# A change to a kernel

A Trainium2 kernel in raw Bass. Each change is traced through the code before it is run; then its result is given, and at the end why.

## The inputs

From the reference program:

~~~python
kernel_name = 'mk_decoder_preln_d1_seqx_r8_9f9217'
~~~

The reference program's inputs, by name, type and shape:

~~~text
x: float32 [128, 64, 128]
ctx_1024: float32 [128, 64, 128]
mask_Bx1xSxS2_bf0: bool [128, 1, 64, 64]
L0_attn_qkv_w: float32 [384, 128]
L0_attn_qkv_b: float32 [384]
L0_attn_out_w: float32 [128, 128]
L0_attn_out_b: float32 [128]
L0_xattn_wq_w: float32 [128, 128]
L0_xattn_wq_b: float32 [128]
L0_xattn_wk_w: float32 [128, 128]
L0_xattn_wk_b: float32 [128]
L0_xattn_wv_w: float32 [128, 128]
L0_xattn_wv_b: float32 [128]
L0_xattn_wo_w: float32 [128, 128]
L0_xattn_wo_b: float32 [128]
L0_xattn_ln_g: float32 [128]
L0_xattn_ln_b: float32 [128]
L0_ffn_centroids: float32 [8, 128]
L0_ffn_ln_g: float32 [8, 128]
L0_ffn_ln_b: float32 [8, 128]
L0_ffn_w1: float32 [8, 512, 128]
L0_ffn_b1: float32 [8, 512]
L0_ffn_w2: float32 [8, 128, 512]
L0_ffn_b2: float32 [8, 128]
~~~

## The kernel

This version passes the check below. Parts that the changes do not touch are left out, as marked.

~~~python
from contextlib import ExitStack
import numpy as np
import concourse.bass as bass
from concourse import mybir
FP32 = mybir.dt.float32
F32R = mybir.dt.float32r
BF16 = mybir.dt.bfloat16
I32 = mybir.dt.int32
U32 = mybir.dt.uint32
ALU = mybir.AluOpType
ACT = mybir.ActivationFunctionType
AX = mybir.AxisListType
P = 128
D = 128
H, HD = 16, 8
SQ = 64
J = 2
TG = J * P
E, F = 8, 512
FC = F // P
EPS = 1e-5
NEG = -1.0e30
RB = 12
# ... lines 24 to 28 left out
    def at(self, n, name):
        if isinstance(n, int):
            n = min(n, self.total - 1)
        return n * len(self.names) + (self.names.index(name) + 1)
    def done(self, name):
        assert self.names[self.next] == name, (self.names[self.next], name)
        self.next = (self.next + 1) % len(self.names)
        return self.sem, 1
# ... lines 37 to 42 left out
    def done(self, name):
        return self.piece[name].done(name)
# ... lines 45 to 49 left out
        self.par = c % 2
# ... lines 51 to 54 left out
class Block:
# ... lines 56 to 63 left out
    def on(self, k):
        return Block(self.c + k, self.it, self.step)
class Waits:
    passed = None
def wait_for(eng, sem, v, alone=False):
    if not isinstance(v, int):
        eng.wait_ge(sem, v)
        if alone or eng.engine in (mybir.EngineType.Pool, mybir.EngineType.SP):
            eng.sem_inc(Waits.passed, 1)
    elif v > 0:
        eng.wait_ge(sem, v)
def wait(eng, steps, n, name, alone=False):
    if isinstance(steps, Stage):
        steps = steps.piece[name]
    wait_for(eng, steps.sem, steps.at(n, name), alone)
def wait_dma(eng, sems, g, count=1):
    wait_for(eng, sems[g.par], (g.half + 1) * (16 * count))
def decoder_kernel(nc, x, ctx, mask, wself, wcross, bcol, brow, cent, w1t, lngb, b1c, w2t, b2r,
                   consts, negq, negk, padc, out):
    NB = x.shape[0]
    T = NB * SQ
    NT = T // P
# ... lines 86 to 92 stand in the diff
    c_rows = ctx.rearrange("b s d -> (b s) d")
    o_rows = out.rearrange("b s d -> (b s) d")
    m_rows = mask.rearrange("b o s k -> (b o s) k").rearrange("(t p) k -> p t k", p=P)
    rows = nc.dram_tensor("expert_rows", [E * CAP + P, ROW], FP32, kind="Internal").ap()
    es = ExitStack()
    with es:
# ... lines 99 to 116 left out
        orow = sb("orow", [P, 2 * D + 3 * E])
# ... lines 118 to 129 left out
        iota8 = cf[:, o:o + E]
# ... lines 131 to 135 left out
        blkno = cf[:, o:o + NBLK]
# ... lines 137 to 149 left out
        ones_b = sb("ones_b", [P, P], BF16)
        bkv = sb("bkv", [P, 2 * D], BF16)
        bo = sb("bo", [P, 2 * D + 3 * E], BF16)
# ... lines 153 to 157 left out
        mean_m = sb("mean_m", [P, P])
        bvx = sb("bvx", [P, P])
        w1 = sb("w1", [P, E, F])
        w2 = sb("w2", [P, E, FC, D])
        gb = sb("gb", [P, 2, E])
        b1 = sb("b1", [P, E, FC])
        b2 = sb("b2", [P, E, D])
# ... lines 165 to 168 left out
        xT = two("xT", [P, TG])
# ... lines 170 to 176 left out
        mt = two("mt", [P, J, 2, 4, 4], BF16)
        prob = two("prob", [P, 4, 512])
        ot = two("ot", [P, J, 8, 2, 16])
        rd = two("rd", [P, J, 8, 2])
        on = two("on", [P, J, 2, 8, HD])
# ... lines 182 to 185 left out
        x1 = two("x1", [P, J, D])
        xn1 = two("xn1", [P, J, D + 3 * E])
        xT1 = two("xT1", [P, TG])
        q2 = two("q2", [P, TG])
        kv2 = two("kv2", [P, J, 2, D])
        mt2 = two("mt2", [P, 2, J, SQ])
        av = two("av", [P, TG])
        y1 = two("y1", [P, J, D + 3 * E])
# ... lines 194 to 215 left out
        cnt = sb("cnt", [P, E])
        rk = two("rk", [P, J, E])
# ... lines 218 to 220 left out
        te = sb("te", [P, E], I32)
        nbf = sb("nbf", [P, E])
        full = sb("full", [P, E])
        upto = sb("upto", [P, E, E])
        below = sb("below", [P, E, E])
        cum1 = sb("cum1", [P, E])
        least = sb("least", [P, E])
        used = sb("used", [P, E + 1])
        step_e = sb("step_e", [P, E])
        skip_e = sb("skip_e", [P, E])
        over = sb("over", [P, E])
        row_k = sb("row_k", [P, NBLK])
        row_2 = sb("row_2", [P, NB2])
        used_0 = sb("used_0", [P, 1])
# ... lines 235 to 237 left out
        bex = sb("bex", [P, NBLK])
        bst = sb("bst", [P, NBLK])
        bti = sb("bti", [P, 2, NBLK], I32)
        pri = sb("pri", [P, E], I32)
# ... lines 242 to 248 left out
        hT = two("hT", [P, FC, P])
        yb = two("yb", [P, D])
        yo = [sb(f"yo{i}", [P, D]) for i in range(4)]
        quad = es.enter_context(nc.psum_tensor("quad", [P, 4, 512], FP32))
# ... lines 253 to 260 stand in the diff
        pe_s = stage_steps("pe_scores_for_max", "s0 s1 s2 s3 | m")
        pe_a = stage_steps("pe_attention", "s0 s1 s2 s3 | p0 | p1")
        pe_t = stage_steps("pe_cross", "cT | out | KV | xT | gram | Q2 | A | o2")
# ... lines 264 to 266 left out
        ac_a = stage_steps("act_exp", "e0 | e1")
        ac_t = stage_steps("act_cross", "cT | kv | n | xT | Q2 | A | s0 s1")
# ... lines 269 to 272 left out
        dv_a = stage_steps("dve_attention", "ot | rd | tr")
        dv_t = stage_steps("dve_cross", "x1 | b0 b1 a0 a1 | mt | y1")
        dv_r = stage_steps("dve_route", "w0 w1 | b0 b1 a0 a1 | ab | af | g | i0 i1 | f | o | al | rk | tot | pr | sl | si")
# ... lines 276 to 289 left out
        d_late = sem("dma_late_constants")
# ... lines 291 to 296 left out
        s_tab = sem("block_table")
# ... lines 298 to 303 left out
        s_pads = sem("pad_rows_known")
# ... lines 305 to 309 left out
        s_early = sem("early_block_table_chain")
# ... lines 311 to 316 left out
        def wait_b(eng, kind, n):
            wait(eng, ffn[kind], n, kind)
        def wait_rows(eng, b):
            wait_for(eng, d_rb[b.c % RB], (b.turn + 1) * 16)
        def wait_out(eng, b):
            wait_for(eng, d_o[b.c % 4], b.quarter * 16)
# ... lines 323 to 336 stand in the diff
        BANK = {
            "max_scores0": bank[0],
            "max_scores1": bank[1],
# ... lines 340 to 355 left out
            "cross_output": bank[4],
            "values_keys0": bank[5],
            "values_keys1": bank[6],
# ... lines 359 to 370 stand in the diff
        @block.sync
        def _(sp):
            i1 = 4 * SQ + D + P
            def late_loads(i):
# ... lines 375 to 407 left out
            def load_again(g):
                wait(sp, dv_t, g.n - 2, "x1")
# ... lines 410 to 412 left out
            def load_ctx(g):
                wait(sp, pe_t, g.n - 2, "cT")
                sp.dma_start(cin[g.par][:, :, :],
                             c_rows[bass.ds(g.n * TG, TG), :].rearrange("(j p) d -> p j d", j=J)
                             ).then_inc(d_c[g.par], 16)
            def one(g):
# ... lines 419 to 425 stand in the diff
                if b.c >= RB:
                    wait_out(sp, b.on(4 - RB))
                wait_b(sp, "dve_yo", b.n - RB)
                at = nc.sync.value_load(bti[0:1, 1, bass.ds(b.n, 1)], min_val=0, max_val=E * CAP)
                sp.dma_start(rb[b.c % RB][:, :], rows[bass.ds(at, P), :]).then_inc(d_rb[b.c % RB], 16)
# ... lines 431 to 443 stand in the diff
            sp.wait_ge(d_s[0], 16 * J * ((NG + 1) // 2))
            sp.wait_ge(d_s[1], 16 * J * (NG // 2))
            for c in range(NB1, NBLK):
# ... lines 447 to 450 left out
        def _(pe):
            mm, tr = nc.tensor.matmul, nc.tensor.transpose
# ... lines 453 to 457 left out
            BEFORE = {
# ... lines 459 to 481 left out
                "values_keys0": [(dv_t, "x1", -1), (dv_r, "tot", -4), (dv_t, "mt", -1)],
                "values_keys1": [(ac_t, "A", -2), (ac_t, "cT", 2), (ac_f, "xT", 2), (dv_t, "mt", -1)],
                "weighted": [(dv_f, "k2", 2), (ac_t, "kv", 0), (dv_a, "ot", -1)],
# ... lines 485 to 492 stand in the diff
                for stage, name, ahead in BEFORE[use] if g.n < FIRST or g.n >= NG - FIRST else BEFORE[use][:1]:
                    wait(pe, stage, g.n + ahead, name)
            def constants():
# ... lines 496 to 500 left out
                mm(to[:, 2 * D:2 * D + E], mean_m[:, :], cT, start=True, stop=True).then_inc(s_pe, 1)
# ... lines 502 to 525 left out
            def max_scores(g):
# ... lines 527 to 534 left out
                for j in range(J):
                    for b in range(2):
                        own = slice((2 * j + b) * SQ, (2 * j + b + 1) * SQ)
# ... lines 538 to 556 left out
            def scores(g):
# ... lines 558 to 562 left out
                for j in range(J):
                    for b in range(2):
                        own = slice((2 * j + b) * SQ, (2 * j + b + 1) * SQ)
                        for r_ in range(4):
                            strip = slice(32 * r_, 32 * r_ + 32)
# ... lines 568 to 598 left out
            def projected(g):
                first(pe, g, s_part, 1)
                if g.n == WHOLE:
# ... lines 602 to 615 stand in the diff
            def x1_turned(g):
                wait(pe, ac_t, g.n, "n")
                free(g, "x1_turned")
                if g.n == 0:
                    wait(pe, ac_t, CT, "cT")
# ... lines 621 to 623 left out
                last.then_inc(*pe_t.done("xT"))
# ... lines 625 to 640 left out
            def cross_queries(g):
                first(pe, g, s_part, 1)
                wait(pe, ac_t, g.n, "xT")
                free(g, "cross_queries")
                mm(BANK["cross_queries"][:, 0:TG], wc[:, 0, :], xT1[g.par][:, :], start=True, stop=True
                   ).then_inc(*pe_t.done("Q2"))
            def values_keys(g):
# ... lines 648 to 650 left out
                for j in range(J):
                    for c in range(2):
                        strip = slice(64 * c, 64 * c + 64)
# ... lines 654 to 659 left out
            def attended(g):
                wait(pe, dv_t, g.n, "mt")
                wait(pe, ac_t, g.n, "Q2")
                free(g, "attended")
                for j in range(J):
                    for b in range(2):
# ... lines 666 to 672 stand in the diff
                free(g, "cross_output")
                W = D + 3 * E
# ... lines 675 to 683 left out
                wait(pe, ac_t, g.n, "A")
                for j in range(J):
                    last = mm(BANK["cross_output"][:, j * W:j * W + D + E], av[g.par][:, j * P:(j + 1) * P], WOX,
                              start=False, stop=j == J - 1)
                last.then_inc(*pe_t.done("o2"))
# ... lines 689 to 695 stand in the diff
                   ohb[g.par][:, 0, :].unsqueeze(1).broadcast_to((P, 2, E)), start=False, stop=False)
                last = mm(bank_[:, 2 * E:3 * E], ones_b[:, :], ohb[g.par][:, 1, :], start=False, stop=True)
                last.then_inc(*pe_r.done("rank"))
            def one(g):
# ... lines 700 to 716 left out
            def expert(b):
                if b.c == NB1:
# ... lines 719 to 753 stand in the diff
                if 1 < c < NBLK:
                    hidden(Block(c))
                second(Block(c - 1), e1)
                if c < NBLK:
# ... lines 758 to 763 stand in the diff
            def masks():
                ac.wait_ge(d_rope, 32)
                cp(bvx[:, :], bc[:, 5:6].broadcast_to((P, P)))
# ... lines 767 to 812 left out
            def exp(g, h_):
                wait(ac, pe_a, g.n - 2, f"p{h_}")
                wait(ac, pe_a, g.n, f"s{2 * h_ + 1}")
                act(prob[g.par][:, 2 * h_:2 * h_ + 2, :], quad[:, 2 * h_:2 * h_ + 2, :], ACT.Exp
                    ).then_inc(*ac_a.done(f"e{h_}"))
# ... lines 818 to 830 left out
            def norm_x1(g):
# ... lines 832 to 838 left out
            def x1_turned(g):
                wait(ac, pe_t, g.n - 2, "o2")
                wait(ac, pe_t, g.n, "xT")
                if g.n == 0:
                    cp(wcx[:, 4 * D:4 * D + E], BANK["x1_turned"][:, TG:TG + E])
                cp(xT1[g.par][:, :], BANK["x1_turned"][:, 0:TG]).then_inc(*ac_t.done("xT"))
            def cross_queries(g):
                wait(ac, pe_t, g.n - 2, "A")
                wait(ac, pe_t, g.n, "Q2")
                act(q2[g.par][:, :], BANK["cross_queries"][:, 0:TG], ACT.Identity, bias=bc[:, 4:5]
                    ).then_inc(*ac_t.done("Q2"))
# ... lines 850 to 856 stand in the diff
                for j in range(J):
                    act(ysq[j][:, :], y1[g.par][:, j, 0:D], ACT.Square, accum_out=ss[g.par][:, j:j + 1]
                        ).then_inc(*ac_t.done(f"s{j}"))
            def token_ids(g):
                first(ac, g, s_pool, 2)
                first(ac, g, s_vec, 1)
                wait_dma(ac, d_s, g.back(2), J)
                cp(pay[g.par][:, :, C_ID].bitcast(I32), tok_i[:, g.n * J:(g.n + 1) * J]).then_inc(*ac_r.done("id"))
            def exp_affinity(g):
# ... lines 866 to 876 left out
            def relu(b, e):
# ... lines 878 to 883 left out
            def expert(b):
                if b.c == NB1:
                    ac.wait_ge(s_tab, 2)
                return nc.scalar.value_load(bti[0:1, 0, bass.ds(b.n, 1)], min_val=0, max_val=E - 1)
            def stage_w1(b, e):
                u = b.c % 2
                cp(w1b[u][:, :], w1[:, bass.ds(e, 1), :].rearrange("p e f -> p (e f)")
                   ).then_inc(*ffn["act_w1"].done("act_w1"))
            def base(b):
                q = b.c % RB
                wait_rows(ac, b)
                wait_b(ac, "dve_yo", b.n - RB)
                act(bs[q][:, :], rb[q][:, 0:D], ACT.Identity, scale=rb[q][:, C_R:C_R + 1],
                    bias=rb[q][:, C_C:C_C + 1]).then_inc(*ffn["act_base"].done("act_base"))
            def first_two(b):
                ac.wait_ge(d_late, 16 * N_LATE)
# ... lines 900 to 909 stand in the diff
                stage(g, 5, attended)
                stage(g, 3, exp, 0)
                stage(g, 3, exp, 1)
# ... lines 913 to 926 left out
            ac.dma_start(cf[:, i0:i1], consts[:, i0:i1]).then_inc(d_ident, 16)
            ac.dma_start(cf[:, 0:i0], consts[:, 0:i0]).then_inc(d_rope, 16)
# ... lines 929 to 939 stand in the diff
                base(b)
                if e2 is not None:
# ... lines 942 to 950 stand in the diff
            def stats(stage, g, src, dst, key, b, a):
                for j in range(J):
# ... lines 953 to 956 left out
            def identities():
# ... lines 958 to 969 left out
                for h_ in range(2):
                    at = slice(64 * h_, 64 * h_ + 64)
                    last = v.tensor_copy(ii[at, :, :], identf[at, at].unsqueeze(1).broadcast_to((64, 2, SQ)))
                last.then_inc(s_zero, 1)
            def picks():
                v.memset(pick[64:128, :, :, :], 0.0).then_inc(s_zero, 1)
                dv.wait_ge(s_zero, 5)
                for b in range(2):
                    at = slice(64 + 32 * b, 96 + 32 * b)
# ... lines 979 to 983 left out
                for c in range(2):
                    at = slice(64 * c, 64 * c + 64)
# ... lines 986 to 1085 left out
            def weighted_turned(g):
                wait(dv, po_a, g.n - 2, "n1")
                wait(dv, pe_a, g.n, "p1")
                v.transpose(ot[g.par][:, :, :, :, :].rearrange("p j x b t -> p (j x b t)"),
                            BANK["weighted"]).then_inc(*dv_a.done("ot"))
            def inverse(g):
                wait(dv, po_a, g.n - 2, "n1")
                wait(dv, dv_a, g.n, "ot")
                v.reciprocal(rd[g.par][:, :, :, :], ot[g.par][:, :, :, :, HD]).then_inc(*dv_a.done("rd"))
            def turned_back(g):
                wait(dv, pe_t, g.n - 2, "out")
                wait(dv, po_a, g.n, "n1")
                v.transpose(ont[g.par][:, :, :, :, :].rearrange("p j b a q -> p (j b a q)"),
                            on[g.par][:, :, :, :, :].rearrange("p j b x d -> p (j b x d)")
                            ).then_inc(*dv_a.done("tr"))
            def x1_sum(g):
                wait_dma(dv, d_xr, g)
# ... lines 1103 to 1109 stand in the diff
                wait(dv, dv_t, g.n, "x1")
                wait(dv, po_t, g.n - 2, "mr")
                stats(dv_t, g, lambda j: x1[g.par][:, j, :], lambda j: mv["T"][g.par][:, j, :], "T", "b", "a")
            def own_head(g):
                wait(dv, pe_t, g.n - 2, "A")
                wait(dv, pe_t, g.n, "gram")
                v.tensor_tensor(mt2[g.par][:, :, :, :],
                                side[:, 1:1 + 2, 0:J * SQ].rearrange("p b (j d) -> p b j d", d=SQ),
                                headmask64[:, :].unsqueeze(1).unsqueeze(1).broadcast_to((P, 2, J, SQ)), ALU.mult
                                ).then_inc(*dv_t.done("mt"))
            def y_sum(g):
# ... lines 1121 to 1130 left out
            def x2_sum(g):
# ... lines 1132 to 1138 left out
            def stats_x2(g):
                wait(dv, dv_r, g.n, "w1")
                stats(dv_r, g, lambda j: pay[g.par][:, j, 0:D], lambda j: pay[g.par][:, j, C_M:C_V + 1],
                      "R", "b", "a")
            def scaled_scores(g):
# ... lines 1144 to 1150 left out
            def affinities(g):
                wait(dv, dv_r, g.n, "ab")
                wait(dv, dv_r, g.n - 2, "i1")
                v.tensor_reduce(af[g.par][:, :, :], tm[g.par][:, :, :, :].rearrange("p j a e -> p j e a"), AX.X,
                                ALU.add).then_inc(*dv_r.done("af"))
            def largest(g):
                wait(dv, po_r, g.n - 2, "z")
                wait(dv, dv_r, g.n - 2, "i1")
                wait(dv, dv_r, g.n, "af")
                v.tensor_reduce(best[g.par][:, :], af[g.par][:, :, :], AX.X, ALU.max).then_inc(*dv_r.done("g"))
            def largest_at(g):
                wait(dv, dv_r, g.n - 2, "f")
                wait(dv, dv_r, g.n, "g")
                for j in range(J):
                    v.scalar_tensor_tensor(at8[g.par][:, j, :], af[g.par][:, j, :], best[g.par][:, j:j + 1],
                                           rank8[:, :], ALU.is_equal, ALU.mult).then_inc(*dv_r.done(f"i{j}"))
            def first_of_them(g):
                wait(dv, dv_r, g.n - 2, "o")
                wait(dv, dv_r, g.n, "i1")
                v.tensor_reduce(lead[g.par][:, :], at8[g.par][:, :, :], AX.X, ALU.max).then_inc(*dv_r.done("f"))
            def choose(g):
# ... lines 1172 to 1177 left out
            def rows_in(b):
# ... lines 1179 to 1181 left out
                v.tensor_scalar(xh[b.c % 2][:, :], rb[q][:, 0:D], rb[q][:, C_M:C_M + 1],
                                rb[q][:, C_A:C_A + 1], ALU.subtract, ALU.mult
                                ).then_inc(*ffn["dve_xh"].done("dve_xh"))
            def relu(b, e):
                u = b.c % 2
                wait_b(dv, "pe_h", b.n)
                for c in range(2, FC):
                    last = v.tensor_scalar(hT[u][:, c, :], HT[u][1][:, (c - 2) * P:(c - 1) * P],
                                           b1[:, bass.ds(e, 1), c], 0.0, ALU.add, ALU.max)
                last.then_inc(*ffn["dve_relu"].done("dve_relu"))
            def expert(b):
# ... lines 1193 to 1219 stand in the diff
                    dv.wait_ge(s_early, 1)
                    v.scalar_tensor_tensor(te[:, :], cnt[:, :], -float(P - 1), over[:, :], ALU.add, ALU.add
                                           ).then_inc(s_early, 1)
            def own_rank(g):
                wait(dv, dv_r, g.n, "rk")
                wait(dv, dv_r, g.n, "o")
                v.tensor_tensor(rk[g.par][:, :, :], rk[g.par][:, :, :], ohb[g.par][:, 0:J, :], ALU.mult
                                ).then_inc(*dv_r.done("pr"))
            def slots(g):
                wait(dv, dv_r, g.n, "pr")
                wait(dv, dv_r, g.n - 2, "si")
                v.tensor_reduce(slf[g.par][:, :], rk[g.par][:, :, :], AX.X, ALU.add).then_inc(*dv_r.done("sl"))
            def slot_numbers(g):
                wait(dv, dv_r, g.n, "sl")
                wait_dma(dv, d_s, g.back(2), J)
                v.tensor_scalar(sli[g.par][:, :], slf[g.par][:, :], 0.0, None, ALU.add).then_inc(*dv_r.done("si"))
            def one(g):
# ... lines 1237 to 1257 left out
                stage(g, 7, largest_at)
                stage(g, 2, partners)
                stage(g, 7, first_of_them)
# ... lines 1261 to 1316 stand in the diff
                if i == LOAD_AT + 4:
                    dv.wait_ge(d_late, 16 * N_LATE)
                    v.tensor_copy(padt[:, C_ID:C_ID + 1].bitcast(I32), padt[:, C_ID:C_ID + 1]).then_inc(s_padt, 1)
# ... lines 1320 to 1322 left out
                v.tensor_reduce(pen[:, :], mk[:, :, :], AX.X, ALU.max).then_inc(s_mask, 1)
                dv.wait_ge(s_mask, 1)
                v.tensor_scalar(pen[:, :], pen[:, :], -3.0e38, 1.0e38, ALU.mult, ALU.mult
# ... lines 1326 to 1332 stand in the diff
                if k == 0:
                    dv.wait_ge(s_early, 15)
                    v.tensor_tensor(ti[:, :], cnt[:, :], over[:, :], ALU.add).then_inc(s_chain, 1)
                if k == 1:
                    dv.wait_ge(s_chain, 1)
                    v.tensor_scalar(ti[:, :], ti[:, :], 7, None, ALU.logical_shift_right).then_inc(s_chain, 1)
                if k == 2:
                    dv.wait_ge(s_chain, 2)
                    v.tensor_tensor(nbf[:, :], ti[:, :], used[:, 0:E], ALU.subtract).then_inc(s_chain, 1)
# ... lines 1342 to 1357 left out
                if k == 7:
                    v.tensor_reduce(bex[:, NB1:NBLK], g2, AX.X, ALU.add)
                    dv.wait_ge(s_chain, 7)
                    v.tensor_reduce(bst[:, NB1:NBLK], n2, AX.X, ALU.add).then_inc(s_chain, 1)
                if k == 8:
                    dv.wait_ge(s_chain, 8)
                    v.tensor_tensor(bst[:, NB1:NBLK], bst[:, NB1:NBLK], row_2[:, :], ALU.add).then_inc(s_chain, 1)
                    v.tensor_scalar(bti[:, 0, NB1:NBLK], bex[:, NB1:NBLK], float(E - 1), None, ALU.min)
                if k == 9:
                    dv.wait_ge(s_chain, 9)
                    v.tensor_scalar(bti[:, 1, NB1:NBLK], bst[:, NB1:NBLK], float(E * CAP), None, ALU.min
                                    ).then_inc(s_tab, 1)
# ... lines 1370 to 1392 stand in the diff
                    e0 = expert(Block(c + 1))
        @block.gpsimd
        def _(po):
# ... lines 1396 to 1422 left out
            def divide(g):
# ... lines 1424 to 1430 left out
            def std_x1(g):
# ... lines 1432 to 1442 left out
            def offset_x1(g):
                first(po, g, d_bias, 16 * N_BIAS)
                wait(po, dv_t, g.n, "a1")
                wait(po, ac_t, g.n, "n")
                v.tensor_tensor(x1[g.par][:, :, :], x1[g.par][:, :, :],
                                LNB.unsqueeze(1).broadcast_to((P, J, D)), ALU.add).then_inc(*po_t.done("x1b"))
# ... lines 1449 to 1458 left out
            def gain(g):
                wait(po, dv_r, g.n - 2, "w1")
                wait(po, dv_t, g.n, "y1")
                v.tensor_tensor(yg[g.par][:, :, :], y1[g.par][:, :, 0:D], LNG.unsqueeze(1).broadcast_to((P, J, D)),
                                ALU.mult).then_inc(*po_t.done("zg"))
# ... lines 1464 to 1473 left out
            def row_scalars(g):
# ... lines 1475 to 1481 left out
            def scaled_affinity(g):
# ... lines 1483 to 1487 left out
            def scatter_rows(g):
# ... lines 1489 to 1496 left out
            def one(g):
# ... lines 1498 to 1510 left out
            v.memset(mean_m[:, :], 1.0 / D)
            for k in range(2):
# ... lines 1513 to 1519 stand in the diff
                v.indirect_dma_start(
# ... lines 1521 to 1527 stand in the diff
    p = np.arange(P)
    half = HD // 2
# ... lines 1530 to 1535 left out
    own = (p[:, None] // HD == p[None, :] // HD) / dk
# ... lines 1537 to 1587 left out
~~~

## The check

Each version is built for the chip and then run in the instruction-level simulator with its race detector on. The run must end, and the outputs must be finite and agree with the reference within bounds. A version can fail by a data race, a semaphore race, a deadlock, NaN or inf, wrong values, a read of memory that it has not written, or a refusal by the build. The simulator fills memory that was never written with NaN and refuses most reads of bytes that still belong to an earlier tile.

## Change 1, to the kernel above

~~~diff
--- before.py
+++ after.py
@@ -86,7 +86,7 @@
     NG = NT // J
     CAP = T + P
     NBLK = NT + E - 1
-    NB1, GT = 12, 12
+    NB1, GT = 32, 20
     NB2 = NBLK - NB1
     assert RB <= NB1 and NB1 * P <= GT * TG - E * (P - 1)
     x_rows = x.rearrange("b s d -> (b s) d")
@@ -253,8 +253,10 @@
         side = es.enter_context(nc.psum_tensor("side", [P, 4, 512], FP32))
         bank = [quad[:, i, :] for i in range(4)] + [side[:, i, :] for i in range(4)]
         M = bank[0:2]
-        XT, YB = bank[0:2], bank[4:6]
+        XT = bank[0:2]
         HT = [bank[2:4], bank[6:8]]
+        def YB(b):
+            return bank[5] if b.c < SHARED else bank[4 + b.c % 2]
         def stage_steps(name, pieces):
             return Stage(name, pieces, NG, sem)
         pe_f = stage_steps("pe_front", "xT | QK | V")
@@ -323,14 +325,12 @@
         block = es.enter_context(nc.Block())
         DEPTH = 8
         FIRST, TOTAL = DEPTH + 2, NG + DEPTH
-        QUIET = 6
+        SHARED = 20
         def stage(g, back, op, *args):
             if g.back(back).within(NG):
                 op(g.back(back), *args)
-        def rounds(eng, one, before_last=None, early=None):
-            for i in range(TOTAL):
-                if i >= NG + QUIET - 1 and before_last:
-                    before_last(i - (NG + QUIET - 1))
+        def rounds(one, count, early=None):
+            for i in range(count):
                 one(Group(i))
                 if early:
                     early(i)
@@ -359,12 +359,16 @@
             "weighted": bank[7],
             "values": bank[4],
         }
+        MOVED = {"ranks": NG - 4, "projected": NG - 1, "attended": NG - 2}
+        def at(use, g):
+            return bank[4] if use in MOVED and g.n >= MOVED[use] else BANK[use]
         N_CONST, N_BIAS, N_LATE, N_WEIGHTS = 3, 10, 4, 2 * E
         LOAD_AT, WEIGHTS_AT = 4, 10
         KV_READY, OUT_READY, WHOLE = 8, 9, 3
         CT = 2
         SETUP = bank[5]
-        EARLY_AT = NG + 4
+        EARLY_AT = NG - 4
+        PARTS = 6
         def first(eng, g, sem_, count):
             if g.n == 0:
                 eng.wait_ge(sem_, count)
@@ -419,7 +423,7 @@
                 stage(g, 2, load_ctx)
                 stage(g, 3, load_again)
                 stage(g, 0, load_x)
-            rounds(nc.sync, one, early=late_loads)
+            rounds(one, NG + 3, early=late_loads)
             sp.wait_ge(s_padt, 1)
             sp.dma_start(rows[E * CAP:E * CAP + P, :], padt[:, :]).then_inc(d_pad, 16)
             def fetch(b):
@@ -431,13 +435,13 @@
             sp.wait_ge(s_tab, 1)
             sp.wait_ge(d_s[0], 16 * J * ((GT + 1) // 2))
             sp.wait_ge(d_s[1], 16 * J * (GT // 2))
-            for c in range(RB):
+            for c in range(NB1 - 4):
                 fetch(Block(c))
             sp.wait_ge(s_pads, 1)
             for e in range(E):
                 at = nc.sync.value_load(pri[0:1, e:e + 1], min_val=0, max_val=(e + 1) * CAP - P)
                 sp.dma_start(rows[bass.ds(at, P), :], padt[:, :]).then_inc(d_pad, 16)
-            for c in range(RB, NB1):
+            for c in range(NB1 - 4, NB1):
                 fetch(Block(c))
             sp.wait_ge(d_pad, 16 * (E + 1))
             sp.wait_ge(s_tab, 2)
@@ -485,8 +489,27 @@
                 "values": [(dv_t, "y1", -4), (dv_s, "x", -2), (ac_t, "Q2", -4), (ac_t, "xT", -4),
                     (ac_f, "V1", -1)],
             }
+            DRAIN = {
+                ("x1_turned", -2): (dv_t, "y1", -3),
+                ("ranks", -4): (ac_t, "xT", -2),
+                ("cross_queries", -2): (dv_r, "tot", -4),
+                ("projected", -1): (ac_t, "Q2", -2),
+                ("attended", -2): (dv_t, "x1", -1),
+                ("cross_output", -2): (ac_t, "A", -2),
+                ("x1_turned", -1): (dv_t, "y1", -2),
+                ("cross_queries", -1): (ac_t, "xT", -1),
+                ("ranks", -3): (ac_t, "Q2", -1),
+                ("attended", -1): (dv_r, "tot", -3),
+                ("cross_output", -1): (ac_t, "A", -1),
+                ("ranks", -2): (dv_t, "y1", -1),
+                ("ranks", -1): (dv_r, "tot", -2),
+            }
             setup = {"bank": None}
             def free(g, use):
+                if (use, g.n - NG) in DRAIN:
+                    stage, name, n = DRAIN[use, g.n - NG]
+                    wait(pe, stage, NG + n, name)
+                    return
                 if setup["bank"] is not None and BANK[use] is setup["bank"]:
                     pe.wait_ge(s_part, 1)
                     setup["bank"] = None
@@ -602,14 +625,14 @@
                     pe.wait_ge(s_part, OUT_READY)
                 free(g, "projected")
                 if g.n < WHOLE:
-                    mm(BANK["projected"][:, 0:J * D], mean_m[:, :], orow[:, 0:D].unsqueeze(1).broadcast_to((P, J, D)),
+                    mm(at("projected", g)[:, 0:J * D], mean_m[:, :], orow[:, 0:D].unsqueeze(1).broadcast_to((P, J, D)),
                        start=True, stop=False)
                 else:
-                    mm(BANK["projected"][:, 0:J * D], ones_b[:, :], bo[:, 0:D].unsqueeze(1).broadcast_to((P, J, D)),
+                    mm(at("projected", g)[:, 0:J * D], ones_b[:, :], bo[:, 0:D].unsqueeze(1).broadcast_to((P, J, D)),
                        start=True, stop=False)
                 wait(pe, dv_a, g.n, "tr")
                 for j in range(J):
-                    last = mm(BANK["projected"][:, j * D:(j + 1) * D],
+                    last = mm(at("projected", g)[:, j * D:(j + 1) * D],
                               ont[g.par][:, j, :, :, :].rearrange("p b a q -> p (b a q)"), wop[:, :],
                               start=False, stop=j == J - 1)
                 last.then_inc(*pe_t.done("out"))
@@ -666,7 +689,7 @@
                         own = slice((2 * j + b) * SQ, (2 * j + b + 1) * SQ)
                         for c in range(2):
                             strip = slice(64 * c, 64 * c + 64)
-                            last = mm(BANK["attended"][strip, own], mt2[g.par][strip, b, j, :], q2[g.par][strip, own],
+                            last = mm(at("attended", g)[strip, own], mt2[g.par][strip, b, j, :], q2[g.par][strip, own],
                                       start=True, stop=True, tile_position=(64 * c, 64 * c))
                 last.then_inc(*pe_t.done("A"))
             def cross_output(g):
@@ -689,7 +712,7 @@
             def ranks(g):
                 wait(pe, dv_r, g.n, "o")
                 free(g, "ranks")
-                bank_ = BANK["ranks"]
+                bank_ = at("ranks", g)
                 mm(bank_[:, 0:(J + 1) * E], tri_b[:, :], ohb[g.par][:, :, :].rearrange("p j e -> p (j e)"),
                    start=True, stop=False)
                 mm(bank_[:, E:3 * E].rearrange("p (a e) -> p a e", e=E), ones_b[:, :],
@@ -719,35 +742,49 @@
                     pe.wait_ge(s_tab, 2)
                 return nc.tensor.value_load(bti[0:1, 0, bass.ds(b.n, 1)], min_val=0, max_val=E - 1)
             def transposed(b):
-                if b.c < 4:
-                    wait_b(pe, "dve_xh", b.n)
+                if b.c == 0:
+                    wait(pe, ac_a, NG - 1, "e0")
+                wait_b(pe, "dve_xh", b.n)
                 tr(XT[b.c % 2][:, 0:P], xh[b.c % 2][:, :], identf).then_inc(*ffn["pe_xT"].done("pe_xT"))
             def hidden(b):
                 u = b.c % 2
+                if b.c == 0:
+                    wait(pe, ac_a, NG - 1, "e1")
+                if b.c == 1:
+                    wait(pe, ac_t, NG - 3, "A")
+                    wait(pe, dv_a, NG - 1, "ot")
+                    wait(pe, dv_t, NG - 1, "mt")
                 if b.c < 2:
                     wait_b(pe, "act_w1", b.n)
-                else:
-                    wait_b(pe, "act_xT", b.n)
+                wait_b(pe, "act_xT", b.n)
                 for c in range(FC):
                     last = mm(HT[u][c // 2][:, (c % 2) * P:(c % 2 + 1) * P], w1b[u][:, c * P:(c + 1) * P],
                               xhT[u][:, :], start=True, stop=True)
                 last.then_inc(*ffn["pe_h"].done("pe_h"))
             def second(b, e):
                 u = b.c % 2
+                if b.c == 0:
+                    wait(pe, dv_t, NG - 1, "mt")
+                if b.c == SHARED:
+                    wait(pe, dv_r, NG - 1, "tot")
+                if 0 < b.c <= SHARED:
+                    wait_b(pe, "dve_yb", b.n - 1)
                 wait_b(pe, "act_relu", b.n)
                 wait_b(pe, "dve_relu", b.n)
                 for c in range(FC):
-                    last = mm(YB[u][:, 0:D], hT[u][:, c, :], w2[:, bass.ds(e, 1), c, :],
+                    last = mm(YB(b)[:, 0:D], hT[u][:, c, :], w2[:, bass.ds(e, 1), c, :],
                               start=c == 0, stop=c == FC - 1)
                 last.then_inc(*ffn["pe_y"].done("pe_y"))
-            def first_blocks(i):
-                if i == TOTAL - 2:
-                    transposed(Block(0))
-                    transposed(Block(1))
-                    hidden(Block(0))
-            rounds(nc.tensor, one, early=first_blocks)
+            rounds(one, NG + 4)
+            g28, g29, g30, g31 = (Group(NG - k) for k in (4, 3, 2, 1))
             pe.wait_ge(s_tab, 1)
             e1 = expert(Block(0))
+            transposed(Block(0))
+            transposed(Block(1))
+            x1_turned(g30)
+            ranks(g28)
+            hidden(Block(0))
+            cross_queries(g30)
             hidden(Block(1))
             transposed(Block(2))
             for c in range(1, NBLK + 1):
@@ -758,6 +795,26 @@
                     e1 = expert(Block(c))
                 if c + 2 < NBLK:
                     transposed(Block(c + 2))
+                if c == 1:
+                    projected(g31)
+                if c == 2:
+                    attended(g30)
+                if c == 3:
+                    cross_output(g30)
+                if c == 5:
+                    x1_turned(g31)
+                if c == 6:
+                    cross_queries(g31)
+                if c == 7:
+                    ranks(g29)
+                if c == 9:
+                    attended(g31)
+                if c == 10:
+                    cross_output(g31)
+                if c == 12:
+                    ranks(g30)
+                if c == 16:
+                    ranks(g31)
         @block.scalar
         def _(ac):
             act, cp = nc.scalar.activation, nc.scalar.copy
@@ -850,7 +907,7 @@
             def attended(g):
                 wait(ac, pe_t, g.n - 2, "o2")
                 wait(ac, pe_t, g.n, "A")
-                cp(av[g.par][:, :], BANK["attended"][:, 0:TG]).then_inc(*ac_t.done("A"))
+                cp(av[g.par][:, :], at("attended", g)[:, 0:TG]).then_inc(*ac_t.done("A"))
             def squares(g):
                 wait(ac, po_t, g.n - 2, "eps2")
                 wait(ac, dv_t, g.n, "y1")
@@ -900,10 +957,10 @@
                 ac.wait_ge(d_weights, 16 * N_WEIGHTS)
                 ac.wait_ge(s_tab, 1)
                 e0, e1 = expert(b), expert(b.on(1))
+                stage_w1(b, e0)
+                stage_w1(b.on(1), e1)
                 turned(b, e0)
-                stage_w1(b, e0)
                 turned(b.on(1), e1)
-                stage_w1(b.on(1), e1)
                 return e0, e1
             def one(g):
                 stage(g, 0, norm_x)
@@ -929,11 +986,8 @@
             ac.dma_start(bc[:, :], bcol).then_inc(d_rope, 16)
             ac.wait_ge(s_pool, 1)
             act(ea1[0][:, 0:1], half[:, 0:1], ACT.Exp)
-            def first_blocks(i):
-                if i == TOTAL - 4:
-                    begun.extend(first_two(Block(0)))
-            begun = []
-            rounds(nc.scalar, one, early=first_blocks)
+            rounds(one, NG + 2)
+            g28, g29, g30, g31 = (Group(NG - k) for k in (4, 3, 2, 1))
             def step(b, e0, last):
                 e2 = expert(b.on(2)) if b.c + 2 < last else None
                 relu(b, e0)
@@ -942,9 +996,40 @@
                     stage_w1(b.on(2), e2)
                     turned(b.on(2), e2)
                 return e2
-            e0, e1 = begun
+            attended(g29)
+            exp(g31, 0)
+            exp(g31, 1)
+            norm_x1(g30)
+            squares(g29)
+            token_ids(g29)
+            e0, e1 = first_two(Block(0))
+            x1_turned(g30)
+            exp_affinity(g28)
+            cross_queries(g30)
             for c in range(NBLK):
                 e0, e1 = e1, step(Block(c), e0, NBLK)
+                if c == 2:
+                    attended(g30)
+                if c == 3:
+                    norm_x1(g31)
+                if c == 4:
+                    squares(g30)
+                    token_ids(g30)
+                if c == 5:
+                    exp_affinity(g29)
+                    x1_turned(g31)
+                if c == 6:
+                    cross_queries(g31)
+                if c == 9:
+                    attended(g31)
+                if c == 10:
+                    exp_affinity(g30)
+                if c == 11:
+                    squares(g31)
+                if c == 13:
+                    token_ids(g31)
+                if c == 16:
+                    exp_affinity(g31)
         @block.vector
         def _(dv):
             v = nc.vector
@@ -1103,7 +1188,7 @@
                 wait(dv, dv_r, g.n - 2, "w1")
                 wait(dv, dv_t, g.n - 2, "a1")
                 wait(dv, pe_t, g.n, "out")
-                v.tensor_tensor(x1[g.par][:, :, :].rearrange("p j d -> p (j d)"), BANK["projected"][:, 0:TG],
+                v.tensor_tensor(x1[g.par][:, :, :].rearrange("p j d -> p (j d)"), at("projected", g)[:, 0:TG],
                                 xr[g.par][:, :, :].rearrange("p j d -> p (j d)"), ALU.add
                                 ).then_inc(*dv_t.done("x1"))
             def stats_x1(g):
@@ -1193,27 +1278,19 @@
                 if b.c == NB1:
                     dv.wait_ge(s_tab, 2)
                 return nc.vector.value_load(bti[0:1, 0, bass.ds(b.n, 1)], min_val=0, max_val=E - 1)
-            def first_half(g):
-                wait(dv, dv_r, g.n, "tot")
-                v.tensor_copy(pri[:, :], cnt[:, :]).then_inc(s_pads, 1)
-                relu(Block(0), expert(Block(0)))
-                rows_in(Block(2))
-                rows_in(Block(3))
             def alpha(g):
-                if g.n == NG - 1:
-                    first_half(g)
                 wait(dv, ac_r, g.n, "al1")
                 v.reciprocal(pay[g.par][:, :, C_AL], ea1[g.par][:, :]).then_inc(*dv_r.done("al"))
             def place(g):
                 wait(dv, dv_r, g.n - 1, "tot")
                 wait(dv, dv_r, g.n - 2, "sl")
                 wait(dv, pe_r, g.n, "rank")
-                v.tensor_tensor(rk[g.par][:, :, :], BANK["ranks"][:, 0:J * E].rearrange("p (j e) -> p j e", e=E),
+                v.tensor_tensor(rk[g.par][:, :, :], at("ranks", g)[:, 0:J * E].rearrange("p (j e) -> p j e", e=E),
                                 cnt[:, :].unsqueeze(1).broadcast_to((P, J, E)), ALU.add
                                 ).then_inc(*dv_r.done("rk"))
             def counted(g):
                 wait(dv, dv_r, g.n, "rk")
-                v.tensor_tensor(cnt[:, :], cnt[:, :], BANK["ranks"][:, J * E:(J + 1) * E], ALU.add
+                v.tensor_tensor(cnt[:, :], cnt[:, :], at("ranks", g)[:, J * E:(J + 1) * E], ALU.add
                                 ).then_inc(*dv_r.done("tot"))
                 if g.n == GT - 1:
                     wait(dv, dv_r, g.n, "tot")
@@ -1261,56 +1338,58 @@
                 stage(g, 7, choose)
                 stage(g, 0, stats_x)
                 stage(g, 4, own_head)
-            def early_table():
+            def early_table(k):
                 one_ = (P, NB1, E)
                 g1, n1 = geb[:, 0:NB1, :], gnb[:, 0:NB1, :]
-                v.tensor_tensor(upto[:, :, :], iota8.unsqueeze(2).broadcast_to((P, E, E)),
-                                iota8.unsqueeze(1).broadcast_to((P, E, E)), ALU.is_ge)
-                v.tensor_scalar(row_k[:, :], blkno, float(P), None, ALU.mult)
-                v.memset(used[:, :], 0.0)
-                dv.wait_ge(s_early, 2)
-                v.tensor_scalar(te[:, :], te[:, :], 7, None, ALU.logical_shift_right).then_inc(s_early, 1)
-                dv.wait_ge(s_early, 3)
-                v.tensor_copy(full[:, :], te[:, :]).then_inc(s_early, 1)
-                dv.wait_ge(s_early, 4)
-                v.tensor_tensor(below[:, :, :], upto[:, :, :], full[:, :].unsqueeze(1).broadcast_to((P, E, E)),
-                                ALU.mult).then_inc(s_early, 1)
-                v.tensor_scalar(step_e[:, :], full[:, :], -float(P), float(CAP), ALU.mult, ALU.add)
-                dv.wait_ge(s_early, 5)
-                v.tensor_reduce(cum1[:, :], below[:, :, :], AX.X, ALU.add).then_inc(s_early, 1)
-                dv.wait_ge(s_early, 6)
-                v.tensor_tensor(g1, blkno[:, 0:NB1].unsqueeze(2).broadcast_to(one_),
-                                cum1[:, :].unsqueeze(1).broadcast_to(one_), ALU.is_ge).then_inc(s_early, 1)
-                v.tensor_scalar(least[:, :], cum1[:, :], float(NB1), None, ALU.min).then_inc(s_early, 1)
-                dv.wait_ge(s_early, 7)
-                v.tensor_tensor(n1, g1, step_e[:, :].unsqueeze(1).broadcast_to(one_), ALU.mult).then_inc(s_early, 1)
-                v.tensor_reduce(bex[:, 0:NB1], g1, AX.X, ALU.add).then_inc(s_early, 1)
-                dv.wait_ge(s_early, 9)
-                v.tensor_reduce(bst[:, 0:NB1], n1, AX.X, ALU.add).then_inc(s_early, 1)
-                dv.wait_ge(s_early, 10)
-                v.tensor_copy(bti[:, 0, 0:NB1], bex[:, 0:NB1])
-                dv.wait_ge(s_early, 11)
-                v.tensor_tensor(bti[:, 1, 0:NB1], bst[:, 0:NB1], row_k[:, 0:NB1], ALU.add).then_inc(s_tab, 1)
-                v.tensor_copy(used[:, 0:1], least[:, 0:1])
-                v.tensor_tensor(used[:, 1:E], least[:, 1:E], least[:, 0:E - 1], ALU.subtract).then_inc(s_early, 1)
-                dv.wait_ge(s_early, 12)
-                v.tensor_tensor(skip_e[:, :], used[:, 1:E + 1], used[:, 0:E], ALU.subtract).then_inc(s_early, 1)
-                v.tensor_scalar(used_0[:, :], used[:, 0:1], float(P), None, ALU.mult).then_inc(s_early, 1)
-                dv.wait_ge(s_early, 13)
-                v.tensor_scalar(skip_e[:, :], skip_e[:, :], float(P), float(CAP), ALU.mult, ALU.add)
-                dv.wait_ge(s_early, 14)
-                v.tensor_scalar(row_2[:, :], row_k[:, 0:NB2], used_0[:, 0:1], None, ALU.add).then_inc(s_early, 1)
+                if k == 0:
+                    v.tensor_tensor(upto[:, :, :], iota8.unsqueeze(2).broadcast_to((P, E, E)),
+                                    iota8.unsqueeze(1).broadcast_to((P, E, E)), ALU.is_ge)
+                    v.tensor_scalar(row_k[:, :], blkno, float(P), None, ALU.mult)
+                    v.memset(used[:, :], 0.0)
+                    dv.wait_ge(s_early, 2)
+                    v.tensor_scalar(te[:, :], te[:, :], 7, None, ALU.logical_shift_right).then_inc(s_early, 1)
+                if k == 1:
+                    dv.wait_ge(s_early, 3)
+                    v.tensor_copy(full[:, :], te[:, :]).then_inc(s_early, 1)
+                    dv.wait_ge(s_early, 4)
+                    v.tensor_tensor(below[:, :, :], upto[:, :, :], full[:, :].unsqueeze(1).broadcast_to((P, E, E)),
+                                    ALU.mult).then_inc(s_early, 1)
+                    v.tensor_scalar(step_e[:, :], full[:, :], -float(P), float(CAP), ALU.mult, ALU.add)
+                if k == 2:
+                    dv.wait_ge(s_early, 5)
+                    v.tensor_reduce(cum1[:, :], below[:, :, :], AX.X, ALU.add).then_inc(s_early, 1)
+                    dv.wait_ge(s_early, 6)
+                    v.tensor_tensor(g1, blkno[:, 0:NB1].unsqueeze(2).broadcast_to(one_),
+                                    cum1[:, :].unsqueeze(1).broadcast_to(one_), ALU.is_ge).then_inc(s_early, 1)
+                    v.tensor_scalar(least[:, :], cum1[:, :], float(NB1), None, ALU.min).then_inc(s_early, 1)
+                if k == 3:
+                    dv.wait_ge(s_early, 7)
+                    v.tensor_tensor(n1, g1, step_e[:, :].unsqueeze(1).broadcast_to(one_), ALU.mult).then_inc(s_early, 1)
+                    v.tensor_reduce(bex[:, 0:NB1], g1, AX.X, ALU.add).then_inc(s_early, 1)
+                    dv.wait_ge(s_early, 9)
+                    v.tensor_reduce(bst[:, 0:NB1], n1, AX.X, ALU.add).then_inc(s_early, 1)
+                if k == 4:
+                    dv.wait_ge(s_early, 10)
+                    v.tensor_copy(bti[:, 0, 0:NB1], bex[:, 0:NB1])
+                    dv.wait_ge(s_early, 11)
+                    v.tensor_tensor(bti[:, 1, 0:NB1], bst[:, 0:NB1], row_k[:, 0:NB1], ALU.add).then_inc(s_tab, 1)
+                    v.tensor_copy(used[:, 0:1], least[:, 0:1])
+                    v.tensor_tensor(used[:, 1:E], least[:, 1:E], least[:, 0:E - 1], ALU.subtract).then_inc(s_early, 1)
+                if k == 5:
+                    dv.wait_ge(s_early, 12)
+                    v.tensor_tensor(skip_e[:, :], used[:, 1:E + 1], used[:, 0:E], ALU.subtract).then_inc(s_early, 1)
+                    v.tensor_scalar(used_0[:, :], used[:, 0:1], float(P), None, ALU.mult).then_inc(s_early, 1)
+                    dv.wait_ge(s_early, 13)
+                    v.tensor_scalar(skip_e[:, :], skip_e[:, :], float(P), float(CAP), ALU.mult, ALU.add)
+                    dv.wait_ge(s_early, 14)
+                    v.tensor_scalar(row_2[:, :], row_k[:, 0:NB2], used_0[:, 0:1], None, ALU.add).then_inc(s_early, 1)
             def setup(i):
                 if i == 5:
                     key_value_bias()
                 if i == 6:
                     output_bias()
-                if i == EARLY_AT:
-                    early_table()
-                if i == TOTAL - 3:
-                    dv.wait_ge(d_late, 16 * N_LATE)
-                    rows_in(Block(0))
-                    rows_in(Block(1))
+                if EARLY_AT <= i < EARLY_AT + PARTS:
+                    early_table(i - EARLY_AT)
                 if i == LOAD_AT + 5:
                     v.tensor_scalar(over[:, :], iota8, -float(CAP), float(P - 1), ALU.mult, ALU.add
                                     ).then_inc(s_early, 1)
@@ -1326,7 +1405,7 @@
                                 ).then_inc(s_mask, 1)
                 dv.wait_ge(s_mask, 2)
                 v.tensor_scalar(pen[:, :], pen[:, :], 0.0, 1.0, ALU.mult, ALU.add).then_inc(s_mask, 1)
-            rounds(nc.vector, one, early=setup)
+            rounds(one, NG + 4, early=setup)
             def last_table(k):
                 two_ = (P, NB2, E)
                 g2, n2 = geb[:, NB1:NBLK, :], gnb[:, NB1:NBLK, :]
@@ -1370,23 +1449,79 @@
             def finish(b, e):
                 u, q = b.c % 2, b.c % RB
                 wait_b(dv, "pe_y", b.n)
-                v.tensor_tensor(yb[u][:, :], YB[u][:, 0:D], b2[:, bass.ds(e, 1), :], ALU.add
+                v.tensor_tensor(yb[u][:, :], YB(b)[:, 0:D], b2[:, bass.ds(e, 1), :], ALU.add
                                 ).then_inc(*ffn["dve_yb"].done("dve_yb"))
                 wait_b(dv, "dve_yb", b.n)
                 wait_b(dv, "act_base", b.n)
                 wait_out(dv, b)
                 v.scalar_tensor_tensor(yo[b.c % 4][:, :], yb[u][:, :], rb[q][:, C_AL:C_AL + 1], bs[q][:, :],
                                        ALU.mult, ALU.add).then_inc(*ffn["dve_yo"].done("dve_yo"))
+            def second_residual(g):
+                x2_sum(g)
+                scaled_scores(g)
+                affinities(g)
+                stats_x2(g)
+            def chosen(g):
+                largest(g)
+                largest_at(g)
+                first_of_them(g)
+                choose(g)
+            def placed(g):
+                place(g)
+                counted(g)
+                own_rank(g)
+                slots(g)
+                slot_numbers(g)
+            g28, g29, g30, g31 = (Group(NG - k) for k in (4, 3, 2, 1))
+            dv.wait_ge(d_late, 16 * N_LATE)
+            rows_in(Block(0))
+            rows_in(Block(1))
             e1, e0 = expert(Block(0)), expert(Block(1))
+            weighted_turned(g31)
+            inverse(g31)
+            rows_in(Block(2))
+            placed(g28)
+            turned_back(g31)
+            rows_in(Block(3))
+            alpha(g28)
+            relu(Block(0), e1)
             for c in range(1, NBLK + 1):
-                if c <= 5:
-                    last_table(2 * c - 2)
+                if c == 2:
+                    second_residual(g29)
+                    x1_sum(g31)
+                    stats_x1(g31)
+                if c == 4:
+                    y_sum(g30)
+                    chosen(g29)
+                if c == 7:
+                    second_residual(g30)
+                if c == 8:
+                    placed(g29)
+                    alpha(g29)
+                if c == 9:
+                    chosen(g30)
+                if c == 11:
+                    y_sum(g31)
+                if c == 13:
+                    placed(g30)
+                    alpha(g30)
+                if c == 14:
+                    second_residual(g31)
+                if c == 15:
+                    chosen(g31)
+                if c == 17:
+                    placed(g31)
+                    wait(dv, dv_r, g31.n, "tot")
+                    v.tensor_copy(pri[:, :], cnt[:, :]).then_inc(s_pads, 1)
+                    alpha(g31)
+                if 18 <= c < 23:
+                    last_table(2 * (c - 18))
                 if c + 3 < NBLK:
                     rows_in(Block(c + 3))
                 if c < NBLK:
                     relu(Block(c), e0)
-                if c <= 5:
-                    last_table(2 * c - 1)
+                if 18 <= c < 23:
+                    last_table(2 * (c - 18) + 1)
                 finish(Block(c - 1), e1)
                 e1 = e0
                 if c + 1 < NBLK:
@@ -1513,7 +1648,7 @@
                 v.memset(sc[k][:, :, 2], 1.0)
             v.memset(ones_b[:, :], 1.0).then_inc(s_pool, 1)
             po.wait_ge(s_pool, 1)
-            rounds(nc.gpsimd, one)
+            rounds(one, NG + 3)
             def scatter(b):
                 number = rb[b.c % RB][:, C_ID:C_ID + 1].bitcast(I32)
                 wait_b(po, "dve_yo", b.n)
@@ -1521,7 +1656,43 @@
                     out=o_rows, out_offset=bass.IndirectOffsetOnAxis(ap=number, axis=0),
                     in_=yo[b.c % 4][:, :], in_offset=None, bounds_check=T - 1, oob_is_err=False
                 ).then_inc(d_o[b.c % 4], 16)
+            g28, g29, g30, g31 = (Group(NG - k) for k in (4, 3, 2, 1))
+            divide(g31)
+            std_y(g29)
+            scatter_rows(g28)
             for c in range(NBLK):
+                if c == 1:
+                    std_x1(g31)
+                    offset_x1(g30)
+                if c == 2:
+                    std_x2(g29)
+                if c == 3:
+                    scaled_affinity(g29)
+                    row_scalars(g29)
+                if c == 4:
+                    gain(g30)
+                    std_y(g30)
+                    offset_x1(g31)
+                if c == 7:
+                    std_x2(g30)
+                if c == 8:
+                    scatter_rows(g29)
+                if c == 9:
+                    scaled_affinity(g30)
+                    row_scalars(g30)
+                if c == 11:
+                    gain(g31)
+                if c == 12:
+                    std_y(g31)
+                if c == 13:
+                    scatter_rows(g30)
+                if c == 14:
+                    std_x2(g31)
+                if c == 15:
+                    scaled_affinity(g31)
+                    row_scalars(g31)
+                if c == 17:
+                    scatter_rows(g31)
                 scatter(Block(c))
 def _constants(nb):
     t = nb * SQ
~~~

### Trace

**Step 1. Hunks in order.**
- `NB1, GT = 32, 20`: size of the early block table and the groups behind it.
- `YB` becomes a function: bank 5 while `b.c < 20`, then bank 4 or 5.
- `rounds(one, count, early)`: no shared length, `QUIET` gone.
- `MOVED`/`at`: ranks from NG-4, projected NG-1 and attended from NG-2 go to bank 4. `EARLY_AT = NG - 4`, `PARTS = 6`.
- SP: NG+3 rounds; 28 fetches before `s_pads`, four after the pad writes.
- PE: `DRAIN` waits, changed FFN waits, NG+4 rounds, leftover stages spread over c.
- ACT: NG+2 rounds, `first_two` reordered, leftovers.
- DVE: `first_half` gone, `early_table(k)`, NG+4 rounds, leftovers, `last_table` at c=18..22.
- Pool: NG+3 rounds, leftovers before `scatter`.

**Step 2. Sizes.** The names g28..g31 suggest NG=32, so NT=64, NBLK=71, NB2=39. The assertion gives 32·128 = 4096 <= 20·256 - 8·127 = 4104, true. Eight experts leave at most 8·127 rows in partial blocks, so at least 32 full blocks exist after group 19. The table is therefore filled with full blocks only.

**Step 3. Are any group stages lost or doubled?** ACT runs i=0..33. `stage(g, 5, attended)` reaches 28, leftovers 29, 30, 31. `exp` at back 3 reaches 30, leftover 31. DVE runs to 35: `largest_at` at back 7 reaches 28, leftovers 29..31; `own_head` at back 4 reaches 31. SP runs to 34: `load_again` at back 3 reaches 31. Most other depths are in left-out lines. `done` asserts names within a piece only and cannot vouch for them. The printed ones agree.

**Step 4. early_table split.** Group 19 sets `te` with `s_early` going to 2, after `LOAD_AT + 5` gave 1. By part: shift 3; full 4, below 5; cum1 6, g1 7, least 8; n1 9, bex 10, bst 11; used 12; skip 13, used_0 14, row_2 15. Each wait names its producer's count or later. i=28..33 lies inside 36 rounds. Late constants are waited on by DVE at i=8. `last_table(0)` waits for 15 at c=18 and follows `wait(dv, dv_r, g31.n, "tot")`. k=9 lands at c=22 and raises `s_tab` to 2; the first `expert(Block(32))` on DVE is at c=31, on ACT at c=30. The order holds.

**Step 5. SP fetches.** `d_s` targets are 16·2·10 = 320 each. Could group 20's increments fill group 18's count? `token_ids` waits on `d_s` of g.back(2) before writing that group's payload, so group 20's scatter follows 18's completion, if `scatter_rows` waits on "id" (left out). fetch(27) needs `dve_yo(15)` and `wait_out` of block 19, d_o[3] >= 64, which is blocks 3, 7, 11, 15. DVE finishes 15 at c=16, and `s_pads` comes at c=17 before finish(16). Fetch 28 needs yo(16), after `s_pads`. No cycle there.

**Step 6. Do fetches 28..31 race the pad writes?** Before, `range(RB, NB1)` was empty, so this is a new overlap. The pads start at each expert's final `cnt`; early blocks end at or below the count after group 19. Late scatters also write at or above that count. The byte ranges are disjoint. The blocks that need pads come after `sp.wait_ge(d_pad, 16 * (E + 1))`.

**Step 7. Bank 4 chain.** PE order against `DRAIN`: x1_turned30 after y1(29); ranks28 after xT(30); queries30 after tot(28); projected31 after Q2(30); attended30 after x1(31); output30 after A(30); x1_turned31 after y1(30); queries31 after xT(31); ranks29 after Q2(31); attended31 after tot(29); output31 after A(31); ranks30 after y1(31); ranks31 after tot(30); `second(20)` after tot(31). Every link waits on the reader of the preceding user. The PSUM page's rule, that two engines must not meet in one bank and quadrant, is met. `values`(31) is also bank 4: its ACT read V1 is a front stage earlier in ACT's queue than norm_x1(30), whose "n" PE awaits. Writer and both readers use the same `at(...)`: projected/x1_sum, attended/ACT copy, ranks/place and counted.

**Step 8. Other banks.** XT is banks 0 and 1, guarded by e0(31). HT[0] is 2 and 3: e1(31). HT[1] is 6 and 7: A(29), ot(31) and mt(31) cover the last attended before the move, weighted and gram. Bank 5: mt(31), while values_keys0(31) itself waited x1(30), tot(27). `second(b)` for 1..20 waits dve_yb(b-1). Block 21 returns to bank 5, whose last reader 19 was awaited at block 20. Block 22 reuses bank 4: dve_relu(22) is issued behind finish(20) on DVE.

**Step 9. FFN buffers.** transposed(c+2) follows hidden(c), which waits act_xT(c). stage_w1(c+2) follows ACT's relu(c), hence pe_h(c). DVE's relu(b) waits pe_h(b), and PE issued second(b-2) before it. `first_two` stages both weights, then turns; hidden waits both kinds for b<2.

**Step 10. Prologue deadlock?** DVE's rows_in(0), rows_in(1) feed PE's transposes, then ACT's turned, then x1_turned30, ranks28, and DVE's placed(28). PE's hidden(0) is issued after ranks28, and DVE needs it only at relu(0). al1(28) needs ACT past x1_turned(30), which PE has issued. turned_back(31) needs Pool's divide(31), first after its rounds. It flows.

**Step 11. Loop deadlock?** Pool work at c starts after DVE pass c. DVE pass c needs Pool's scatter(c-5). Pool std_x1(31) at c=1 waits a1(31), DVE pass 2, which needs only Pool's earlier work. norm_x1(31) at ACT 3, x1_turned31 at PE 5, y1(30) at DVE 4: consistent. scaled_affinity(29) at Pool 3 can wait for chosen(29) at DVE 4, which needs scatter(0) or older. al1(29) at ACT 5 comes before alpha at DVE 8. attended31: PE 9, ACT 9; output31 PE 10; y_sum31 DVE 11; squares ACT 11; std_y Pool 12; second_residual31 DVE 14; chosen31 DVE 15; Pool 15; exp ACT 16; ranks31 PE 16; placed31 and alpha DVE 17; scatter Pool 17. x2_sum31's likely need of d_s(29) is met by Pool 8. No edge points backwards.

**Step 12. Names.** `at` is also a local in `fetch`, `picks` and the SP body; SP never calls `at(...)`, and the printed callers have no such local. Operands keep engines and memories.

**Step 13. Weighing.** The riskiest new access is the shared bank 4 during FFN, closed by `DRAIN` and `wait(pe, dv_r, NG - 1, "tot")`. Left-out stage depths and waits in Pool and `x2_sum` remain the doubt. No printed line leads to a failure; the forecast is a pass.

Verdict before the run: it passes the check (chance of passing: 80 in 100).

### Result

The version passed the check. It also gave the right result on a Trainium2 chip.

## Why change 1 passed

A near version deadlocked:

~~~text
DeadlockException: Deadlock detected!
simulate(): machine quiescent with 45 timeline(s) still parked — deadlock:
  core 0 I-13043: parked on SemWait { wait: SyncWait { sync_type: semaphore, id: 114, ant_name: Some("pe_cross_A"), wait_mode: sem_ge_imm, wait_value: Some(31), wait_reg: None }, receive_overhead_ns: 8 }
  core 0 I-19547: parked on SemWait { wait: SyncWait { sync_type: semaphore, id: 147, ant_name: Some("dve_route_w0"), wait_mode: sem_ge_imm, wait_value: Some(60), wait_reg: None }, receive_overhead_ns: 11 }
[cut]
~~~

From that version to this one:

~~~diff
--- before.py
+++ after.py
@@ -1488,8 +1488,7 @@
             for c in range(1, NBLK + 1):
                 if c == 2:
+                    second_residual(g29)
                     x1_sum(g31)
                     stats_x1(g31)
-                if c == 3:
-                    second_residual(g29)
                 if c == 4:
                     y_sum(g30)
~~~

The easiest place to break is the order inside DVE pass `c == 2`. `x1_sum(g31)` contains `wait(dv, dv_r, g.n - 2, "w1")`. With NG = 32 that names group 29, since `x1` has two buffers chosen by `g.par` and groups 29 and 31 share one. The piece `w0 w1` counts two steps per group, so the target is 29·2 + 2 = 60. The producer of `w1` for group 29 is on the same in-order Vector queue, in `second_residual(g29)` (likely its `x2_sum`, whose body is left out). The passing version calls `second_residual(g29)` before `x1_sum(g31)`, so the increment is issued ahead of its wait.

The near version issues it at `c == 3`, behind the wait. The message shows this: `dve_route_w0` parked at 60, likely the wait in `x1_sum(g31)`. Then x1(31) never comes, and `("attended", -2): (dv_t, "x1", -1)` holds PE before attended(g30). ACT's `attended(g30)` then waits for `pe_cross_A` at 31, the other printed line. The message does not name the instructions' functions. The deciding rule comes from the code: a queue cannot pass its own wait to reach the increment that meets it.

The trace in hindsight. The forecast was right. Step 11 carried the deadlock question, but it covered pass 2 only with "which needs only Pool's earlier work" and never tested `x1_sum(g31)` against w1(29), the edge that the near version breaks. Its "No edge points backwards" is true, yet unproved there. The numbers recount correctly: 4104, 39, 320, 64, the `s_early` counts up to 15 and the `DRAIN` links. Step 3's depths, step 5's "id" wait, step 7's bank 4 membership and V1 argument, and step 11's `x2_sum` need rest on left-out lines. The simulator pass shows no fault from these in this version's checked run, and the chip run gave the right result.

To carry over. When pipeline stages are unrolled by hand into another loop, list for each moved stage its waits on its own engine's semaphores, buffer-reuse waits such as `g.n - 2` included, and check that the producing stage is issued earlier on that queue, within one pass too.
